# A change to a kernel

A Trainium2 kernel in raw Bass. Each change is traced through the code before it is run; then its result is given, and at the end why.

## The inputs

From the reference program:

~~~python
kernel_name = 'mk_prb_d1_jaxref_r8_5cb91b'
~~~

The reference program's inputs, by name, type and shape:

~~~text
L0_attn_x: float32 [16, 256, 128]
L0_attn_Wq: float32 [128, 128]
L0_attn_bq: float32 [128]
L0_attn_Wk: float32 [128, 128]
L0_attn_bk: float32 [128]
L0_attn_Wv: float32 [128, 128]
L0_attn_bv: float32 [128]
L0_attn_Wo: float32 [128, 128]
L0_attn_bo: float32 [128]
L0_attn_rel_k: float32 [257, 8]
L0_attn_rel_v: float32 [257, 8]
L0_ffn_W1: float32 [512, 128]
L0_ffn_b1: float32 [512]
L0_ffn_W2: float32 [128, 512]
L0_ffn_b2: float32 [128]
~~~

## The kernel

This version passes the check below. Parts that the changes do not touch are left out, as marked.

~~~python
import math
from contextlib import ExitStack
import numpy as np
import concourse.bass as bass
from concourse import mybir
F32 = mybir.dt.float32
F16 = mybir.dt.float16
BF16 = mybir.dt.bfloat16
U32 = mybir.dt.uint32
ALU = mybir.AluOpType
ACT = mybir.ActivationFunctionType
X_AXIS = mybir.AxisListType.X
B, S, D = 16, 256, 128
H = 16
HD = D // H
M = 128
NREL = 2 * M + 1
FF = 4 * D
P = 128
TOK = B * S
KH = S // P
FT = FF // P
G, HH = 4, 4
PARTS = 3
KR = PARTS * 32
QN = 32
NQB = S // QN
J, Q0 = 4, 8
BG = B // 8
UNITS = B
COLS = H * QN
CH = 4
NCH = TOK // (CH * P)
VD = HH * HD
VC = 2 * VD + 1
RC = 2 * HD + 1
QH = QN // 2
LO = COLS // 2
REL_PARTS = (4, 4, 4, 4, 5, 5, 6)
EW = 2 * S - 1 - 24
ESTART = EW - S
EWIN = S + Q0 - 1
PAD = S - 1 - M
NU = 2 * S - P
LN_EPS = 1e-5
Q_EPS = 1e-5
SCALE = 1.0 / math.sqrt(HD)
def wait(eng, sem, value):
    if isinstance(value, int) and value <= 0:
        return
    eng.wait_ge(sem, value)
def layer_kernel(nc, x, wqT, bq, wkT, bk, wvT, bv, woT, bo, rel_kT, rel_v, w1T, b1, w2T, b2, out):
    ctx = ExitStack()
    with ctx:
        def sb(name, shape, dt):
            return ctx.enter_context(nc.sbuf_tensor(name, shape, dt))
        def sem(name):
            return ctx.enter_context(nc.semaphore(name))
        q_dram = nc.dram_tensor("q_dram", (2, D, TOK), F16, kind="Internal").ap()
        relv_dram = nc.dram_tensor("relv_dram", (2 * S, HD), F32, kind="Internal").ap()
        y_dram = nc.dram_tensor("y_dram", (P, TOK // P, D), F32, kind="Internal").ap()
        identf = sb("identf", [P, P], F32)
        identb = sb("identb", [P, P], BF16)
        negid = sb("negid", [P, P], BF16)
        sel = sb("sel", [P, QN], F16)
        hmask = sb("hmask", [P, HH], F32)
        kst = sb("kst", [KR, G, TOK], F16)
        e4 = sb("e4", [KR, EW], F16)
        qbd = sb("qbd", [KR, 2, G, HH, J * 8 * Q0], F16)
        qrel = sb("qrel", [KR, H, J, 8 * Q0], F16)
        qrel_by_q = sb("qrel_by_q", [KR, 4, Q0, H * J, 2], F16)
        v_sb = sb("v_sb", [P, TOK // P, G, VC], F16)
        gv = sb("gv", [P, NU, RC], F16)
        ewin = sb("ewin", [KR, EWIN], F16)
# ... lines 75 to 79 left out
        at = [0]
# ... lines 81 to 95 left out
        q_hi, q_lo = carve([TOK], F16), carve([TOK], F16)
# ... lines 97 to 116 left out
        bcol = sb("bcol", [P, 2 + FT], F32)
# ... lines 118 to 137 left out
        ps_s = ctx.enter_context(nc.psum_tensor("ps_s", [P, 2, KH, COLS], F32))
        ps_t = ctx.enter_context(nc.psum_tensor("ps_t", [P, 512], F32))
        ps_o = ctx.enter_context(nc.psum_tensor("ps_o", [P, 512], F32))
        ps_r = ctx.enter_context(nc.psum_tensor("ps_r", [P, 512], F32))
        ps_y = ctx.enter_context(nc.psum_tensor("ps_y", [P, 512], F32))
        q_out = [sem(f"q_out{i}") for i in range(BG)]
        q_in = [sem(f"q_in{i}") for i in range(BG)]
        qrel_in, by_q_ready = sem("qrel_in"), sem("by_q_ready")
        kst_in, kst_last, y_out = sem("kst_in"), sem("kst_last"), sem("y_out")
        build_first(nc, locals())
        build_main(nc, locals())
def query_source(v, s, bg):
    return v["q_dram"].rearrange("s (h d) (a n c) -> s a h d n c", d=HD, a=BG, n=NQB)[1 if s == 2 else 0, bg]
def load_rel_queries(eng, v, qb, bg):
    for s in range(PARTS):
        src = query_source(v, s, bg)
        for k in range(4):
            rows = slice(32 * s + HD * k, 32 * s + HD * k + HD)
            own = src.rearrange("h d n c -> d h n c")[:, :, bass.ds(qb, 1), 64 * k:64 * k + 64][:, :, 0, :]
            eng.dma_start(v["qrel"][rows, :, k, :], own).then_inc(v["qrel_in"], 16)
def load_queries(eng, v, qb, bg):
    for s in range(PARTS):
        src = query_source(v, s, bg)
        for k in range(4):
            rows = slice(32 * s + HD * k, 32 * s + HD * k + HD)
            own = src.rearrange("(g k) d n c -> k d g n c", k=HH)[k, :, :, bass.ds(qb, 1), :][:, :, 0, :]
            eng.dma_start(v["qbd"][rows, bg, :, k, :], own).then_inc(v["q_in"][bg], 16)
def stack_keys(eng, v, i, signal):
    cols = bass.ds(i * (2 * CH * P), 2 * CH * P)
    for g in range(G):
        for s, part in enumerate(("k_hi", "k_lo", "k_hi")):
            eng.dma_start(v["kst"][32 * s:32 * s + 32, g, cols], v[part][32 * g:32 * g + 32, cols]).then_inc(signal, 16)
def save_rest(eng, v, i):
    own = bass.ds(i * (2 * CH), 2 * CH)
    eng.dma_start(v["y_dram"][:, own, :], v["x_sb"][:, own, :]).then_inc(v["y_out"], 16)
def build_first(nc, v):
    x, out = v["x"], v["out"]
    q_dram, relv_dram, y_dram = v["q_dram"], v["relv_dram"], v["y_dram"]
    w16, hf, xT16, bhl, pick = v["w16"], v["hf"], v["xT16"], v["bhl"], v["pick"]
    x_sb, xn, xT, hid = v["x_sb"], v["xn"], v["xT"], v["hid"]
    q_hi, q_lo, k_hi, k_lo = v["q_hi"], v["q_lo"], v["k_hi"], v["k_lo"]
    kst, e4, v_sb, gv, gvraw, eraw = v["kst"], v["e4"], v["v_sb"], v["gv"], v["gvraw"], v["eraw"]
    wqkv, bvb, bobb, bo2b, onesf, bcol = v["wqkv"], v["bvb"], v["bobb"], v["bo2b"], v["onesf"], v["bcol"]
# ... lines 181 to 184 left out
    ps_s, ps_t, ps_o, ps_r, ps_y = v["ps_s"], v["ps_t"], v["ps_o"], v["ps_r"], v["ps_y"]
    ps_f = ps_s[:, 1, 1, :]
    ctx = ExitStack()
    with ctx:
        def sem(name):
            return ctx.enter_context(nc.semaphore(name))
# ... lines 191 to 196 left out
        var_ready, rstd_ready, xn_ready = sem("var_ready"), sem("rstd_ready"), sem("xn_ready")
        xnT_ready, xT_ready = sem("xnT_ready"), sem("xT_ready")
        q_ready, k_ready, v_ready = sem("q_ready"), sem("k_ready"), sem("v_ready")
        qhi_ready, khi_ready, qlo_ready, klo_ready = sem("qhi_ready"), sem("khi_ready"), sem("qlo_ready"), sem("klo_ready")
        v_copied, h_ready, hid_used, f_ready, y_ready = sem("v_copied"), sem("h_ready"), sem("hid_used"), sem("f_ready"), sem("y_ready")
        hhi_ready, hlo_ready, xhi_ready, xlo_ready = sem("hhi_ready"), sem("hlo_ready"), sem("xhi_ready"), sem("xlo_ready")
        bias_ready = sem("bias_ready")
        q_out, kst_in, y_out = v["q_out"], v["kst_in"], v["y_out"]
        block = ctx.enter_context(nc.Block())
        x_t = x.rearrange("b (h p) d -> p (b h) d", p=P)
        def loop(eng, body):
            for i in range(NCH // 2):
                body(i, i == NCH // 2 - 1)
        def tiles(i, p, n=CH):
            return bass.ds(i * (2 * n) + p * n, n)
        def by_pair(t):
            return t.rearrange("p (m x q y) -> p m x q y", m=NQB * J, x=B // 2, y=2)
        def save_queries(eng, bg):
            eng.wait_ge(qlo_ready, NCH // 2 * (bg + 1))
            for s, src in enumerate((q_hi, q_lo)):
                eng.dma_start(q_dram[s].rearrange("p (a m c) -> a p m c", a=BG, m=NQB * J)[bg],
                              src.rearrange("p (m a c) -> p m a c", a=BG, m=NQB * J)[:, :, bg, :]).then_inc(q_out[bg], 16)
        @block.sync
        def _(sp):
            half = TOK // P // 2
            sp.dma_start(x_sb[:, 0:CH, :], x_t[:, 0:CH, :]).then_inc(x_in[0], 16)
            sp.dma_start(x_sb[:, CH:2 * CH, :], x_t[:, CH:2 * CH, :]).then_inc(x_in[1], 16)
            sp.dma_start(wqkv[:, 0, :], v["wqT"]).then_inc(w_in, 16)
            sp.dma_start(wqkv[:, 1, :], v["wkT"]).then_inc(w_in, 16)
            sp.dma_start(wqkv[:, 2, :], v["wvT"]).then_inc(w_in, 16)
            sp.dma_start(bcol[:, 0:1], v["bq"].rearrange("(p o) -> p o", o=1)).then_inc(w_in, 16)
            sp.dma_start(bcol[:, 1:2], v["bk"].rearrange("(p o) -> p o", o=1)).then_inc(w_in, 16)
            with nc.allow_non_contiguous_dma(reason="512 bias values"):
                sp.dma_start(bcol[:, 2:2 + FT], v["b1"].rearrange("(t p) -> p t", p=P)).then_inc(w_in, 16)
            for t, src in ((bvb, "bv"), (bobb, "bo"), (bo2b, "b2")):
                sp.dma_start(t, v[src].rearrange("(o d) -> o d", o=1).to_broadcast([P, D])).then_inc(w_in, 16)
            sp.dma_start(x_sb[:, 2 * CH:half, :], x_t[:, 2 * CH:half, :]).then_inc(x_in[2], 16)
            sp.dma_start(x_sb[:, half:, :], x_t[:, half:, :]).then_inc(x_in[3], 16)
            sp.dma_start(relv_dram[0:PAD, :], v["rel_v"][0:1, :].to_broadcast([PAD, HD])).then_inc(relv_out, 16)
            sp.dma_start(relv_dram[PAD:PAD + NREL, :], v["rel_v"][:, :]).then_inc(relv_out, 16)
            sp.dma_start(relv_dram[PAD + NREL:2 * S, :],
                         v["rel_v"][NREL - 1:NREL, :].to_broadcast([2 * S - PAD - NREL, HD])).then_inc(relv_out, 16)
            sp.wait_ge(relv_out, 48)
            win = bass.AP(tensor=relv_dram.tensor, offset=0, ap=[[HD, P], [1, NU * HD]])
            sp.dma_start(gvraw.rearrange("p u d -> p (u d)"), win).then_inc(gv_in, 16)
            sp.wait_ge(pads_ready, 2)
            for s in range(PARTS):
                for j in range(J):
                    r0, c0 = 32 * s + HD * j, PAD - 24 + 8 * j
                    sp.dma_start(eraw[r0:r0 + HD, c0:c0 + NREL], v["rel_kT"]).then_inc(e_in, 16)
            for half, (i0, i1) in enumerate(((0, NCH // 4), (NCH // 4, NCH // 2 - 1))):
                for i in range(i0, i1):
                    sp.wait_ge(klo_ready, 2 * i + 2)
                    stack_keys(sp, v, i, kst_in)
                    sp.wait_ge(y_ready, 2 * i + 2)
                    save_rest(sp, v, i)
                if half == 0:
                    save_queries(sp, 0)
            sp.wait_ge(q_out[0], 32)
            sp.wait_ge(zero_q, 2)
            load_rel_queries(sp, v, 0, 0)
            load_queries(sp, v, 0, 0)
            save_queries(sp, 1)
        @block.scalar
        def _(act):
            act.dma_start(w1_sb[:, 0, :], v["w1T"]).then_inc(ff_in, 16)
            act.dma_start(w1_sb[:, 1, :].rearrange("p (t n) -> p t n", t=FT),
                          v["w2T"].rearrange("(t p) n -> p t n", p=P)).then_inc(ff_in, 16)
            with nc.allow_non_contiguous_dma(reason="end rows of rel_k"):
                for end in range(2):
                    src = bass.AP(tensor=v["rel_kT"].tensor, offset=end * (NREL - 1), ap=[[0, KR // HD], [NREL, HD], [1, 1]])
                    act.dma_start(rcol[:, end:end + 1], src).then_inc(pad_in, 16)
            def copy_xT(c, p):
                act.wait_ge(xnT_ready, c + 1)
                wait(act, v_ready, c - 1)
                nc.scalar.activation(xT[:, p, :], ps_t[:, :], ACT.Copy).then_inc(xT_ready, 1)
                nc.scalar.activation(xT16[:, p, 0, :], ps_t[:, :], ACT.Copy).then_inc(xhi_ready, 1)
            def hidden(c, f):
                act.wait_ge(h_ready, c * FT + f + 1)
                wait(act, hlo_ready, c * FT + f - 1)
                nc.scalar.activation(hf[:, f % 2, :], ps_s[:, 0, f % 2, :], ACT.Relu, bias=bcol[:, 2 + f:3 + f])
                wait(act, hid_used, (c - 1) * FT + f + 1)
                nc.scalar.activation(hid[:, 0, f, :], ps_s[:, 0, f % 2, :], ACT.Relu,
                                     bias=bcol[:, 2 + f:3 + f]).then_inc(hhi_ready, 1)
            copy_xT(0, 0)
            act.wait_ge(w_in, 144)
            def body(i, last):
                for p in range(2):
                    c = 2 * i + p
                    act.wait_ge(q_ready, c + 1)
                    for b in range(2):
                        dst = by_pair(q_hi)[:, :, bass.ds(2 * i + p, 1), :, b]
                        ins = nc.scalar.activation(dst[:, :, 0, :], ps_o[:, S * b:S * b + S].rearrange("p (m q) -> p m q", q=Q0),
                                                   ACT.Identity, bias=bcol[:, 0:1])
                    ins.then_inc(qhi_ready, 1)
                    if not (last and p == 1):
                        copy_xT(c + 1, 1 - p)
                    hidden(c, 0)
                    hidden(c, 1)
                    act.wait_ge(k_ready, c + 1)
                    nc.scalar.activation(k_hi[:, tiles(i, p, CH * P)], ps_r[:, :], ACT.Identity,
                                         bias=bcol[:, 1:2]).then_inc(khi_ready, 1)
                    hidden(c, 2)
                    hidden(c, 3)
            loop(act, body)
        @block.gpsimd
        def _(pool):
            nc.gpsimd.memset(identf[:, :], 0.0).then_inc(zero_ready, 1)
            nc.gpsimd.memset(onesf, 1.0).then_inc(ones_ready, 1)
            nc.gpsimd.memset(neghalf[:, :], -0.5).then_inc(ones_ready, 1)
            pool.wait_ge(zero_ready, 1)
            nc.gpsimd.affine_select(out=identf[:, :], in_=identf[:, :], compare_op=ALU.not_equal, fill=1.0, base=0,
                                    pattern=[[-1, P]], channel_multiplier=1).then_inc(ident_ready, 1)
            pool.wait_ge(ones_ready, 2)
            def inverse_deviation(c, p):
                pool.wait_ge(var_ready, c + 1)
                nc.gpsimd.tensor_tensor(rstd[:, p, :], vare[:, p, :], neghalf[:, :], ALU.pow).then_inc(rstd_ready, 1)
            def hidden_low(c, f):
                pool.wait_ge(hhi_ready, c * FT + f + 1)
                nc.gpsimd.tensor_tensor(hid[:, 1, f, :], hf[:, f % 2, :], hid[:, 0, f, :], ALU.subtract).then_inc(hlo_ready, 1)
            inverse_deviation(0, 0)
            inverse_deviation(1, 1)
            nc.gpsimd.memset(v["qbd"][:, :, :, :, :].rearrange("p s g h c -> p (s g h c)").bitcast(F32), 0.0).then_inc(zero_q, 1)
            def body(i, last):
                for p in range(2):
                    if not last:
                        inverse_deviation(2 * i + p + 2, p)
                    for f in range(FT):
                        hidden_low(2 * i + p, f)
                    if isinstance(i, int) and i + p == 0:
                        nc.gpsimd.memset(v["qrel"][:, :, :, :].rearrange("p h j c -> p (h j c)").bitcast(F32), 0.0).then_inc(zero_q, 1)
            loop(pool, body)
        @block.vector
        def _(dve):
            done = [0]
            def step(ins):
                done[0] = done[0] + 1
                ins.then_inc(dve_step, 1)
                dve.wait_ge(dve_step, done[0])
            def statistics(i, p, c):
                for t in range(CH):
                    last = nc.vector.bn_stats(stats[:, p, t, :], x_sb[:, bass.ds(i * 2 * CH + p * CH + t, 1), :][:, 0, :])
                step(last)
                st, m = stats[:, p, :, :], mv[:, p, :, :]
                nc.vector.tensor_tensor(m[:, :, 0], st[:, :, 1], st[:, :, 4], ALU.add)
                nc.vector.tensor_tensor(m[:, :, 1], st[:, :, 1], st[:, :, 4], ALU.subtract)
                step(nc.vector.tensor_tensor(m[:, :, 2], st[:, :, 2], st[:, :, 5], ALU.add))
                nc.vector.tensor_scalar(m[:, :, 0], m[:, :, 0], 0.5, None, ALU.mult)
                nc.vector.tensor_scalar(m[:, :, 2], m[:, :, 2], 1.0 / D, LN_EPS, ALU.mult, ALU.add)
                step(nc.vector.tensor_tensor(m[:, :, 1], m[:, :, 1], m[:, :, 1], ALU.mult))
                nc.vector.scalar_tensor_tensor(out=vare[:, p, :], in0=m[:, :, 1], scalar=0.25, in1=m[:, :, 2],
                                               op0=ALU.mult, op1=ALU.add).then_inc(var_ready, 1)
# ... lines 349 to 383 left out
            nc.vector.tensor_tensor(bhl[32:64, 0, :], bo2b[32:64, :], bhl[32:64, 0, :], ALU.subtract)
            nc.vector.tensor_tensor(bhl[32:64, 1, :], bvb[32:64, :], bhl[32:64, 1, :], ALU.subtract).then_inc(bias_ready, 1)
            dve.wait_ge(xhi_ready, 1)
            nc.vector.tensor_tensor(xT16[:, 0, 1, :], ps_t[:, :], xT16[:, 0, 0, :], ALU.subtract).then_inc(xlo_ready, 1)
            dve.wait_ge(pad_in, 32)
            mid = PAD + M
            nc.vector.tensor_copy(eraw[:, 0:mid], rcol[:, 0:1].to_broadcast([KR, mid])).then_inc(pads_ready, 1)
            nc.vector.tensor_copy(eraw[:, mid:], rcol[:, 1:2].to_broadcast([KR, EW - mid])).then_inc(pads_ready, 1)
            start = done[0]
            def body(i, last):
                done[0] = start + i * 6
                for p in range(2):
                    c = 2 * i + p
                    dve.wait_ge(qhi_ready, c + 1)
                    for b in range(2):
                        lo, hi = (by_pair(t)[:, :, bass.ds(2 * i + p, 1), :, b][:, :, 0, :]
                                  for t in (q_lo, q_hi))
                        ins = nc.vector.scalar_tensor_tensor(
                            out=lo, in0=ps_o[:, S * b:S * b + S].rearrange("p (m q) -> p m q", q=Q0),
                            scalar=bcol[:, 0:1], in1=hi, op0=ALU.add, op1=ALU.subtract)
                    ins.then_inc(qlo_ready, 1)
                    if not last:
                        statistics(i + 1, p, c + 2)
                    if not (last and p == 1):
                        dve.wait_ge(xhi_ready, c + 2)
                        nc.vector.tensor_tensor(xT16[:, 1 - p, 1, :], ps_t[:, :], xT16[:, 1 - p, 0, :],
                                                ALU.subtract).then_inc(xlo_ready, 1)
                    if not (isinstance(i, int) and c == 0):
                        add_hidden(c - 1, bass.ds(i * (2 * CH) + (p * CH - CH), CH))
                    dve.wait_ge(khi_ready, c + 1)
                    nc.vector.scalar_tensor_tensor(
                        out=k_lo[:, tiles(i, p, CH * P)], in0=ps_r[:, :], scalar=bcol[:, 1:2],
                        in1=k_hi[:, tiles(i, p, CH * P)], op0=ALU.add, op1=ALU.subtract).then_inc(klo_ready, 1)
                    if not last:
                        normalize(i + 1, p, c + 2)
                    dve.wait_ge(v_ready, c + 1)
                    v4 = ps_y[:, :].rearrange("p (t g e) -> p t g e", t=CH, g=G)
                    v_hi = v_sb[:, tiles(i, p), :, 0:VD]
                    nc.vector.tensor_copy(v_hi, v4).then_inc(v_copied, 1)
                    dve.wait_ge(v_copied, 2 * c + 1)
                    nc.vector.tensor_tensor(v_sb[:, tiles(i, p), :, VD + 1:VC], v4, v_hi,
                                            ALU.subtract).then_inc(v_copied, 1)
                    if isinstance(i, int) and i == 0 and p == 1:
                        dve.wait_ge(e_in, 16 * PARTS * J)
                        nc.vector.tensor_copy(e4[:, :], eraw[:, :]).then_inc(tab_ready, 1)
                        dve.wait_ge(tab_ready, 1)
                        nc.vector.tensor_tensor(e4[32:64, :], eraw[32:64, :], e4[32:64, :], ALU.subtract)
                        rel_v_table(0)
                    if last:
                        rel_v_table(1 + p)
            def add_hidden(c, own):
                dve.wait_ge(f_ready, c + 1)
                nc.vector.tensor_tensor(x_sb[:, own, :], ps_f.rearrange("p (t n) -> p t n", t=CH),
                                        x_sb[:, own, :], ALU.add).then_inc(y_ready, 1)
# ... lines 438 to 461 left out
        def _(pe):
            def transpose(c, p):
                pe.wait_ge(xn_ready, c + 1)
                wait(pe, xlo_ready, c)
                for t in range(CH):
                    ins = nc.tensor.transpose(ps_t[:, P * t:P * t + P], xn[:, p, t, :], identf[:, :])
                ins.then_inc(xnT_ready, 1)
# ... lines 469 to 480 left out
            def down(c):
                wait(pe, y_ready, c)
                for f in range(FT):
                    pe.wait_ge(hlo_ready, c * FT + f + 1)
                    for t in range(CH):
                        for x in range(2):
                            ins = nc.tensor.matmul(ps_f[:, P * t:P * t + P], hid[:, x, f, P * t:P * t + P],
                                                   w16[:, 1, P * f:P * f + P], start=(f == 0 and x == 0 and t == 0),
                                                   stop=False, skip_group_check=True)
                    ins.then_inc(hid_used, 1)
                add_bias(ps_f, 0).then_inc(f_ready, 1)
            def add_bias(bank, which):
                return nc.tensor.matmul(bank.rearrange("p (t n) -> p t n", t=CH), pick[0:64, :],
                                        bhl[0:64, which, :].rearrange("p (o n) -> p o n", o=1).to_broadcast([64, CH, D]),
                                        start=False, stop=True, skip_group_check=True)
            def body(i, last):
                for p in range(2):
                    c = 2 * i + p
                    pe.wait_ge(xT_ready, c + 1)
                    wait(pe, qlo_ready, c)
                    nc.tensor.matmul(ps_o[:, :], wqkv[:, 0, :], xT[:, p, :], start=True, stop=True).then_inc(q_ready, 1)
                    if not (last and p == 1):
                        transpose(c + 1, 1 - p)
                    if isinstance(i, int) and c == 0:
                        pe.wait_ge(wq_ready, 1)
                    pe.wait_ge(xlo_ready, c + 1)
                    up(c, p, 0)
                    up(c, p, 1)
                    if not (isinstance(i, int) and c == 0):
                        down(c - 1)
                    wait(pe, klo_ready, c)
                    nc.tensor.matmul(ps_r[:, :], wqkv[:, 1, :], xT[:, p, :], start=True, stop=True).then_inc(k_ready, 1)
                    up(c, p, 2)
                    up(c, p, 3)
                    wait(pe, v_copied, 2 * c)
                    if isinstance(i, int) and c == 0:
                        pe.wait_ge(bias_ready, 1)
                    for t in range(CH):
                        nc.tensor.matmul(ps_y[:, P * t:P * t + P], xT[:, p, P * t:P * t + P], wqkv[:, 2, :],
                                         start=(t == 0), stop=False, skip_group_check=True)
                    add_bias(ps_y[:, :], 1).then_inc(v_ready, 1)
            loop(pe, body)
            down(NCH - 1)
def build_main(nc, v):
    q_dram, q_out = v["q_dram"], v["q_out"]
    kst, e4, qbd, qrel, qrel_by_q, v_sb, gv, probs = v["kst"], v["e4"], v["qbd"], v["qrel"], v["qrel_by_q"], v["v_sb"], v["gv"], v["probs"]
    s0, p32, rsum = v["s0"], v["p32"], v["rsum"]
    attT, xr, mx, mcol = v["attT"], v["xr"], v["mx"], v["mcol"]
    obd2, gwin, ewin = v["obd2"], v["gwin"], v["ewin"]
    rden, rmask, obd, rrden, hmask, sel = v["rden"], v["rmask"], v["obd"], v["rrden"], v["hmask"], v["sel"]
    identb, negid = v["identb"], v["negid"]
    ps_s, ps_o, ps_r, ps_y = v["ps_s"], v["ps_o"], v["ps_r"], v["ps_y"]
# ... lines 533 to 535 left out
    y_ps = ps_y[:, 0:8 * QN].rearrange("p (b q) -> p b q", b=8)
    NDMA = PARTS * 4
    qrel_words = qrel[:, :, :, :].rearrange("p h j c -> p (h j c)").bitcast(U32)
    by_q_words = qrel_by_q[:, :, :, :, :].rearrange("p x q m y -> p (x q m y)").bitcast(U32)
    BY_Q = ((), (), (), (0,), (1,), (2,), (), (3,))
    y_dram, out, identf, ps_t = v["y_dram"], v["out"], v["identf"], v["ps_t"]
    OUT_PARTS = [(bg, qh) for qh in range(KH) for bg in range(BG)]
    NT = TOK // P
    y_sb = v["big"][:, 0:NT * D].rearrange("p (t n) -> p t n", n=D)
    y_v, y_src = (t.rearrange("p (b h) d -> p h b d", h=KH) for t in (y_sb, y_dram))
    at = NT * D
# ... lines 547 to 551 left out
    ALL = NQB * UNITS
    ctx = ExitStack()
    with ctx:
        def sem(name):
            return ctx.enter_context(nc.semaphore(name))
# ... lines 557 to 563 left out
        rsum_ready, gwin_ready, ewin_ready = sem("rsum_ready"), sem("gwin_ready"), sem("ewin_ready")
# ... lines 565 to 572 left out
        def loop(eng, body):
            for qb in range(NQB):
                body(qb, qb == NQB - 1)
        def unit(qb, k):
            if k < 0 and isinstance(qb, int) and qb == 0:
                return None
            return (qb - 1, k + UNITS) if k < 0 else (qb, k)
        def pair_words(x, q, n):
            src = qrel_words.rearrange("p (m x q) -> p x q m", m=H * J, x=4)[:, x, q:q + n, :]
            dst = by_q_words.rearrange("p (x q m) -> p x q m", x=4, q=Q0)[:, x, q:q + n, :]
            return src, dst
        @block.gpsimd
        def _(pool):
            def half_pair(x, half):
                src, dst = pair_words(x, Q0 // 2 * half, Q0 // 2)
                nc.gpsimd.tensor_copy(dst, src).then_inc(by_q_ready, 1)
            def body(qb, last):
                for k in range(UNITS):
                    n = UNITS * qb + k
                    for x in BY_Q[k % 8] if not (last and k >= 8) else ():
                        su = qb * BG + k // 8 + 1
                        pool.wait_ge(qrel_in, (su + 1) * (16 * NDMA))
                        pool.wait_ge(scores_ready, 8 * (su - 1) + 2 * x + 2)
                        pool.wait_ge(maxT_ready, n + 1)
                        half_pair(x, 0)
                        pool.wait_ge(half_copied, n + 2)
                        pool.wait_ge(scores_ready, n + 2)
                        half_pair(x, 1)
            loop(pool, body)
        @block.sync
        def _(sp):
            save_rest(sp, v, NCH // 2 - 1)
            stack_keys(sp, v, NCH // 2 - 1, v["kst_last"])
            def body(qb, last):
                for bg in range(BG):
                    su = qb * BG + bg
                    if isinstance(qb, int) and qb == 0:
                        if bg == 0:
                            continue
                        sp.wait_ge(q_out[bg], 32)
                    sp.wait_ge(by_q_ready, 8 * su)
                    load_rel_queries(sp, v, qb, bg)
                    wait(sp, scores_ready, 8 * (su - 1))
                    load_queries(sp, v, qb, bg)
            loop(sp, body)
            sp.wait_ge(max_ready, ALL)
            sp.dma_start(wo_sb, v["woT"]).then_inc(wo_in, 16)
            sp.wait_ge(rel_ready, 4 * NQB - 2)
            for m, (bg, qh) in enumerate(OUT_PARTS):
                sp.dma_start(y_v[:, qh, 8 * bg:8 * bg + 8, :], y_src[:, qh, 8 * bg:8 * bg + 8, :]).then_inc(y_in[m], 16)
            for m, (bg, qh) in enumerate(OUT_PARTS):
                sp.wait_ge(y_sum_ready, 2 * (m + 1))
                sp.dma_start(out_t[qh, :, 8 * bg:8 * bg + 8, :], y_v[:, qh, 8 * bg:8 * bg + 8, :]).then_inc(y_sum_out, 16)
            sp.wait_ge(y_sum_out, 16 * len(OUT_PARTS))
        @block.tensor
        def _(pe):
            def scores(qb, k):
# ... lines 630 to 633 left out
                if k == 0:
                    pe.wait_ge(ewin_ready, qb + 1)
                if isinstance(qb, int) and qb == 0 and S * k == (NCH - 2) * CH * P:
                    pe.wait_ge(v["kst_last"], 16 * PARTS * G)
                for kh in range(KH):
                    wait(pe, (exp0_ready, exp_ready)[kh], UNITS * qb + k - 1)
                    bank = ps_s[:, k % 2, kh, :]
                    for g in range(G):
                        rhs = qbd[:, k // 8, g, :, :].rearrange("p h (j x q y) -> p (h j) x q y", j=J, x=4, y=2)[:, :, k % 8 // 2, :, k % 2]
                        nc.tensor.matmul(bank[:, P * g:P * g + P], kst[:, g, S * k + P * kh:S * k + P * kh + P], rhs,
                                         start=(g == 0), stop=False, skip_group_check=True)
                    for q in range(Q0):
                        rhs = qrel_by_q[:, k % 8 // 2, q, :, k % 2]
                        lhsT = ewin[:, P * kh + Q0 - 1 - q:P * kh + Q0 - 1 - q + P]
                        ins = nc.tensor.matmul(bank.rearrange("p (m q) -> p m q", q=Q0)[:, :, q], lhsT, rhs,
                                               start=False, stop=(q == Q0 - 1), skip_group_check=True)
                    ins.then_inc((half_ready, scores_ready)[kh], 1)
            def pv(qb, k):
                n = UNITS * qb + k
                pe.wait_ge(hi_ready, n + 1)
                pe.wait_ge(lo_ready, KH * (n + 1))
                wait(pe, obd_ready, n)
                for g in range(G):
                    for kh in range(KH):
                        hi, lo = (probs[:, k // 8, x, kh, k % 8, P * g:P * g + P] for x in range(2))
                        val = v_sb[:, KH * k + kh, g, :]
                        nc.tensor.matmul(o_ps[:, g, :], hi, val[:, 0:VD + 1], start=(g == 0 and kh == 0), stop=False,
                                         skip_group_check=True)
                        nc.tensor.matmul(o_ps[:, g, 0:VD], hi, val[:, VD + 1:VC], start=False, stop=False,
                                         skip_group_check=True)
                        ins = nc.tensor.matmul(o_ps[:, g, :], lo, val[:, 0:VD + 1], start=False,
                                               stop=(g == G - 1 and kh == KH - 1), skip_group_check=True)
                ins.then_inc(pv_ready, 1)
            def transposed(qb, k):
                pe.wait_ge(obd_lo_ready, UNITS * qb + k + 1)
                if k % 8 == 0:
                    wait(pe, oT_copied, BG * qb + k // 8)
                for x in range(2):
                    ins = nc.tensor.matmul(y_ps[:, k % 8, :], obd2[:, k % 2, x, :, :, :].rearrange("p g h d -> p (g h d)"), sel[:, :],
# ... lines 673 to 727 left out
            def body(qb, last):
                for k in range(UNITS):
                    n = UNITS * qb + k
                    pe.wait_ge(max_ready, n + 1)
                    wait(pe, mcol_ready, n)
                    for g in range(G):
                        ins = nc.tensor.transpose(ps_tb[:, g, :], mx[:, P * g:P * g + P], identb[:, :])
                    ins.then_inc(maxT_ready, 1)
                    if k < UNITS - 1:
                        scores(qb, k + 1)
                    elif not last:
                        scores(qb + 1, 0)
                    if unit(qb, k - 3):
                        pv(*unit(qb, k - 3))
                    pe.wait_ge(mcol_ready, n + 1)
                    for kh in range(KH):
                        for g in range(G):
                            ins = nc.tensor.matmul(ps_s[:, k % 2, kh, P * g:P * g + P],
                                                   mcol[:, k % 2, g:g + 1].to_broadcast([P, P]), negid[:, :],
                                                   start=False, stop=(g == G - 1), skip_group_check=True)
                        ins.then_inc((shifted0, shifted)[kh], 1)
                    if unit(qb, k - 5):
                        transposed(*unit(qb, k - 5))
                    relative_step(qb, k)
# ... lines 752 to 779 left out
        def _(act):
            def copy_oT(qb, bg):
                act.wait_ge(oT_ready, 8 * (BG * qb + bg + 1))
                nc.scalar.activation(attT[:, 8 * bg:8 * bg + 8, bass.ds(qb * QN, QN)], y_ps[:, :, :],
                                     ACT.Copy).then_inc(oT_copied, 1)
            def copy_half(qb, k):
                n = UNITS * qb + k
                act.wait_ge(half_ready, n + 1)
                wait(act, max_ready, n)
                nc.scalar.activation(s0[:, :], ps_s[:, k % 2, 0, :], ACT.Copy).then_inc(half_copied, 1)
# ... lines 790 to 816 left out
            def body(qb, last):
                for k in range(UNITS):
                    if unit(qb, k - 1):
                        exponentials(*unit(qb, k - 1))
                    if unit(qb, k - 5):
                        high_outputs(*unit(qb, k - 5))
                    if k == 13:
                        copy_oT(qb, 0)
                    if k == 5 and unit(qb, -1):
                        copy_oT(qb - 1, 1)
                    if unit(qb, k - 1):
                        high_part(*unit(qb, k - 1), 0)
                    if k < UNITS - 1:
                        copy_half(qb, k + 1)
                    elif not last:
                        copy_half(qb + 1, 0)
                    if unit(qb, k - 1):
                        high_part(*unit(qb, k - 1), 1)
                    if k == UNITS - 2 and not last:
                        act.wait_ge(scores_ready, UNITS * (qb + 1))
                        rel_k_window(qb + 1)
                    if 9 <= k < 9 + QN // 8:
                        piece = k - 9
                        if piece == 0 and unit(qb, -1):
                            act.wait_ge(rel_ready, 4 * qb)
                        first = QN - 8 - 8 * piece
                        for kh in range(KH):
                            win = gv[:, bass.ds(qb * -QN + (P * kh + S - QN + first), 8), :]
                            ins = nc.scalar.activation(gwin[:, kh, first:first + 8, :], win, ACT.Copy)
                        ins.then_inc(gwin_ready, 1)
            def rel_k_window(qb):
                nc.scalar.activation(ewin[:, :], e4[:, bass.ds(qb * -QN + (ESTART - Q0 + 1), EWIN)], ACT.Copy).then_inc(ewin_ready, 1)
            rel_k_window(0)
            copy_half(0, 0)
            loop(act, body)
            def components_together(m):
                for half in range(2):
                    act.wait_ge(d_ready, 2 * m + half + 1)
                    wait(act, relT_ready, 2 * (m - 1))
                    nc.scalar.activation(orel[:, m % 2, :, :, 4 * half:4 * half + 4],
                                         ps_s[:, 0, half, :].rearrange("p (d b h) -> p b h d", d=4, b=8),
                                         ACT.Copy).then_inc(orel_ready, 1)
            exponentials(NQB - 1, UNITS - 1)
            high_outputs(NQB - 1, UNITS - 5)
# ... lines 861 to 872 left out
        def _(dve):
            def maximum(qb, k):
                n = UNITS * qb + k
                dve.wait_ge(half_copied, n + 1)
                dve.wait_ge(scores_ready, n + 1)
                nc.vector.tensor_tensor(mx[:, :], s0[:, :], ps_s[:, k % 2, 1, :], ALU.max).then_inc(max_ready, 1)
            def low_part(qb, k, kh):
                dve.wait_ge((hi0_ready, hi_ready)[kh], UNITS * qb + k + 1)
                nc.vector.tensor_tensor(probs[:, k // 8, 1, kh, k % 8, :], p32[:, k % 2, kh, :],
                                        probs[:, k // 8, 0, kh, k % 8, :], ALU.subtract).then_inc(lo_ready, 1)
# ... lines 883 to 886 left out
            def by_query(x):
                src, dst = pair_words(x, 0, Q0)
                nc.vector.tensor_copy(dst, src).then_inc(by_q_ready, 2)
            def denominators(qb, k):
                dve.wait_ge(pv_ready, UNITS * qb + k + 1)
                nc.vector.reciprocal(rden[:, :], o_ps[:, :, VD]).then_inc(rden_ready, 1)
# ... lines 893 to 912 left out
            def divide_relative(qb, bg, half):
                done = 2 * (BG * qb + bg) + half + 1
                dve.wait_ge(rrden_ready, done)
                dve.wait_ge(rsum_ready, done)
                nc.vector.tensor_tensor(xr[:, bg, bass.ds(qb * QN + QH * half, QH), :], rsum[:, :, :],
                                        rrden[:, :].rearrange("p (q o) -> p q o", o=1).to_broadcast([P, QH, HD]),
                                        ALU.mult).then_inc(rel_copied, 1)
# ... lines 920 to 925 left out
            def body(qb, last):
                for k in range(UNITS):
                    n = UNITS * qb + k
                    dve.wait_ge(maxT_ready, n + 1)
                    wait(dve, shifted, n - 1)
                    nc.vector.tensor_reduce(mcol[:, k % 2, :], ps_tb, X_AXIS, ALU.max).then_inc(mcol_ready, 1)
                    if unit(qb, k - 4):
                        mask_outputs(*unit(qb, k - 4))
                    if unit(qb, k - 5):
                        low_outputs(*unit(qb, k - 5))
                    rel = relative_of(qb, k)
                    if rel:
                        sum_relative(*rel)
                    if unit(qb, k - 1):
                        low_part(*unit(qb, k - 1), 0)
                    if k < UNITS - 1:
                        maximum(qb, k + 1)
                    elif not last:
                        maximum(qb + 1, 0)
                    if unit(qb, k - 3):
                        denominators(*unit(qb, k - 3))
                    if unit(qb, k - 1):
                        low_part(*unit(qb, k - 1), 1)
                    if unit(qb, k - 3):
                        denominators_by_head(*unit(qb, k - 3))
                    rel = relative_of(qb, k - 1) if k else None
                    if rel:
                        divide_relative(*rel)
            dve.wait_ge(qrel_in, 16 * NDMA)
            for x in range(4):
                by_query(x)
            maximum(0, 0)
            loop(dve, body)
            def outputs(k):
                denominators(NQB - 1, k)
                denominators_by_head(NQB - 1, k)
                mask_outputs(NQB - 1, k)
            def sum_terms(m):
                bg, qh = OUT_PARTS[m]
                dve.wait_ge(oT_copied, (BG * NQB // KH, BG * NQB - 1 + bg)[qh])
                for half in range(2):
                    dve.wait_ge(relT_ready, 2 * m + half + 1)
                    wait(dve, out_ready, 2 * (m - 1))
                    b0 = 8 * bg + 4 * half
                    nc.vector.tensor_tensor(oT[:, m % 2, 4 * P * half:4 * P * half + 4 * P].rearrange("p (b q) -> p b q", b=4),
                                            ps_s[:, 1, half, :].rearrange("p (b q) -> p b q", b=4),
                                            attT[:, b0:b0 + 4, P * qh:P * qh + P], ALU.add).then_inc(oT_sum_ready, 1)
            def add_rest(m):
                bg, qh = OUT_PARTS[m]
# ... lines 975 to 1005 left out
def kernel(**inputs):
# ... lines 1007 to 1014 left out
    for name, short in names.items():
# ... lines 1016 to 1018 left out
        args[short] = nc.dram_tensor(f"in_{short}", a.shape, mybir.dt.from_np(a.dtype), kind="ExternalInput").ap()
    out = nc.dram_tensor("out", (B, S, D), F32, kind="ExternalOutput").ap()
# ... lines 1021 to 1024 left out
~~~

## The check

Each version is built for the chip and then run in the instruction-level simulator with its race detector on. The run must end, and the outputs must be finite and agree with the reference within bounds. A version can fail by a data race, a semaphore race, a deadlock, NaN or inf, wrong values, a read of memory that it has not written, or a refusal by the build. The simulator fills memory that was never written with NaN and refuses most reads of bytes that still belong to an earlier tile. The race detector takes semaphore waits and drains, with what follows from them, as order. Queue order serves between TensorE's matmuls and transposes, except in the row-tile case below; on another engine it does not order a compute instruction's write after an earlier compute instruction's read, whatever the distance. It also counts as data races, when nothing orders them, two engines on one PSUM bank and 32-partition quadrant, reads included; two matmuls from different row tiles of one tiling mode into one bank and quadrant; and two Pool instructions in which different Q7 cores both read or both write the same 16 partitions, the cores being counted from each operand's start partition. A wait on an engine's compute instruction covers its earlier compute instructions. Most reads of SBUF or PSUM bytes last written under another tensor's name are refused, padding included.

## Change 1, to the kernel above

~~~diff
--- before.py
+++ after.py
@@ -37,9 +37,9 @@
 QH = QN // 2
 LO = COLS // 2
 REL_PARTS = (4, 4, 4, 4, 5, 5, 6)
-EW = 2 * S - 1 - 24
+EW = 2 * S - J
 ESTART = EW - S
-EWIN = S + Q0 - 1
+EWIN = S + J * (Q0 - 1)
 PAD = S - 1 - M
 NU = 2 * S - P
 LN_EPS = 1e-5
@@ -57,6 +57,7 @@
         def sem(name):
             return ctx.enter_context(nc.semaphore(name))
         q_dram = nc.dram_tensor("q_dram", (2, D, TOK), F16, kind="Internal").ap()
+        qr_dram = nc.dram_tensor("qr_dram", (2, D, TOK), F16, kind="Internal").ap()
         relv_dram = nc.dram_tensor("relv_dram", (2 * S, HD), F32, kind="Internal").ap()
         y_dram = nc.dram_tensor("y_dram", (P, TOK // P, D), F32, kind="Internal").ap()
         identf = sb("identf", [P, P], F32)
@@ -66,9 +67,11 @@
         hmask = sb("hmask", [P, HH], F32)
         kst = sb("kst", [KR, G, TOK], F16)
         e4 = sb("e4", [KR, EW], F16)
-        qbd = sb("qbd", [KR, 2, G, HH, J * 8 * Q0], F16)
+        qbd = sb("qbd", [KR, 2, G, HH, 8 * QN], F16)
         qrel = sb("qrel", [KR, H, J, 8 * Q0], F16)
-        qrel_by_q = sb("qrel_by_q", [KR, 4, Q0, H * J, 2], F16)
+        by_q_room = sb("by_q_room", [P, 4 * Q0 * H * J * 2], F16)
+        qrel_by_q = by_q_room[0:KR, :].rearrange("p (x q m y) -> p x q m y", x=4, q=Q0, y=2)
+        q_nat = by_q_room[:, :].rearrange("p (i s n b q) -> p i s n b q", i=2, s=2, n=NQB, b=4)
         v_sb = sb("v_sb", [P, TOK // P, G, VC], F16)
         gv = sb("gv", [P, NU, RC], F16)
         ewin = sb("ewin", [KR, EWIN], F16)
@@ -141,23 +144,24 @@
         ps_r = ctx.enter_context(nc.psum_tensor("ps_r", [P, 512], F32))
         ps_y = ctx.enter_context(nc.psum_tensor("ps_y", [P, 512], F32))
         q_out = [sem(f"q_out{i}") for i in range(BG)]
+        nat_out = sem("nat_out")
         q_in = [sem(f"q_in{i}") for i in range(BG)]
         qrel_in, by_q_ready = sem("qrel_in"), sem("by_q_ready")
         kst_in, kst_last, y_out = sem("kst_in"), sem("kst_last"), sem("y_out")
         build_first(nc, locals())
         build_main(nc, locals())
-def query_source(v, s, bg):
-    return v["q_dram"].rearrange("s (h d) (a n c) -> s a h d n c", d=HD, a=BG, n=NQB)[1 if s == 2 else 0, bg]
+def query_source(t, s, bg):
+    return t.rearrange("s (h d) (a n c) -> s a h d n c", d=HD, a=BG, n=NQB)[1 if s == 2 else 0, bg]
 def load_rel_queries(eng, v, qb, bg):
     for s in range(PARTS):
-        src = query_source(v, s, bg)
+        src = query_source(v["qr_dram"], s, bg)
         for k in range(4):
             rows = slice(32 * s + HD * k, 32 * s + HD * k + HD)
             own = src.rearrange("h d n c -> d h n c")[:, :, bass.ds(qb, 1), 64 * k:64 * k + 64][:, :, 0, :]
             eng.dma_start(v["qrel"][rows, :, k, :], own).then_inc(v["qrel_in"], 16)
 def load_queries(eng, v, qb, bg):
     for s in range(PARTS):
-        src = query_source(v, s, bg)
+        src = query_source(v["q_dram"], s, bg)
         for k in range(4):
             rows = slice(32 * s + HD * k, 32 * s + HD * k + HD)
             own = src.rearrange("(g k) d n c -> k d g n c", k=HH)[k, :, :, bass.ds(qb, 1), :][:, :, 0, :]
@@ -172,7 +176,8 @@
     eng.dma_start(v["y_dram"][:, own, :], v["x_sb"][:, own, :]).then_inc(v["y_out"], 16)
 def build_first(nc, v):
     x, out = v["x"], v["out"]
-    q_dram, relv_dram, y_dram = v["q_dram"], v["relv_dram"], v["y_dram"]
+    q_dram, qr_dram, relv_dram, y_dram = v["q_dram"], v["qr_dram"], v["relv_dram"], v["y_dram"]
+    q_nat = v["q_nat"]
     w16, hf, xT16, bhl, pick = v["w16"], v["hf"], v["xT16"], v["bhl"], v["pick"]
     x_sb, xn, xT, hid = v["x_sb"], v["xn"], v["xT"], v["hid"]
     q_hi, q_lo, k_hi, k_lo = v["q_hi"], v["q_lo"], v["k_hi"], v["k_lo"]
@@ -197,10 +202,12 @@
         var_ready, rstd_ready, xn_ready = sem("var_ready"), sem("rstd_ready"), sem("xn_ready")
         xnT_ready, xT_ready = sem("xnT_ready"), sem("xT_ready")
         q_ready, k_ready, v_ready = sem("q_ready"), sem("k_ready"), sem("v_ready")
+        nat_hi_ready, nat_lo_ready = sem("nat_hi_ready"), sem("nat_lo_ready")
         qhi_ready, khi_ready, qlo_ready, klo_ready = sem("qhi_ready"), sem("khi_ready"), sem("qlo_ready"), sem("klo_ready")
         v_copied, h_ready, hid_used, f_ready, y_ready = sem("v_copied"), sem("h_ready"), sem("hid_used"), sem("f_ready"), sem("y_ready")
         hhi_ready, hlo_ready, xhi_ready, xlo_ready = sem("hhi_ready"), sem("hlo_ready"), sem("xhi_ready"), sem("xlo_ready")
         bias_ready = sem("bias_ready")
+        nat_out = v["nat_out"]
         q_out, kst_in, y_out = v["q_out"], v["kst_in"], v["y_out"]
         block = ctx.enter_context(nc.Block())
         x_t = x.rearrange("b (h p) d -> p (b h) d", p=P)
@@ -209,13 +216,24 @@
                 body(i, i == NCH // 2 - 1)
         def tiles(i, p, n=CH):
             return bass.ds(i * (2 * n) + p * n, n)
-        def by_pair(t):
-            return t.rearrange("p (m x q y) -> p m x q y", m=NQB * J, x=B // 2, y=2)
+        def own_residues(t, c, b):
+            return t.rearrange("p (n j x q y) -> p n j x q y", n=NQB, j=J, x=B // 2, y=2)[:, :, :, c, :, b]
+        def by_residue(b):
+            return ps_o[:, S * b:S * b + S].rearrange("p (n q j) -> p n j q", n=NQB, j=J)
+        def natural(t):
+            return t.rearrange("p (b n q) -> p n b q", b=2, q=QN)
         def save_queries(eng, bg):
             eng.wait_ge(qlo_ready, NCH // 2 * (bg + 1))
             for s, src in enumerate((q_hi, q_lo)):
-                eng.dma_start(q_dram[s].rearrange("p (a m c) -> a p m c", a=BG, m=NQB * J)[bg],
+                eng.dma_start(qr_dram[s].rearrange("p (a m c) -> a p m c", a=BG, m=NQB * J)[bg],
                               src.rearrange("p (m a c) -> p m a c", a=BG, m=NQB * J)[:, :, bg, :]).then_inc(q_out[bg], 16)
+        def save_natural(eng, i):
+            eng.wait_ge(nat_hi_ready, 2 * i + 2)
+            eng.wait_ge(nat_lo_ready, 2 * i + 2)
+            bg, part = i // BG, i % BG
+            for s in range(2):
+                dst = q_dram[s].rearrange("p (a n x c) -> a x p n c", a=BG, n=NQB, x=2)[bg, part]
+                eng.dma_start(dst, q_nat[:, i % 2, s, :, :, :].rearrange("p n b q -> p n (b q)")).then_inc(nat_out, 16)
         @block.sync
         def _(sp):
             half = TOK // P // 2
@@ -242,12 +260,13 @@
             sp.wait_ge(pads_ready, 2)
             for s in range(PARTS):
                 for j in range(J):
-                    r0, c0 = 32 * s + HD * j, PAD - 24 + 8 * j
+                    r0, c0 = 32 * s + HD * j, PAD - (J - 1) + j
                     sp.dma_start(eraw[r0:r0 + HD, c0:c0 + NREL], v["rel_kT"]).then_inc(e_in, 16)
             for half, (i0, i1) in enumerate(((0, NCH // 4), (NCH // 4, NCH // 2 - 1))):
                 for i in range(i0, i1):
                     sp.wait_ge(klo_ready, 2 * i + 2)
                     stack_keys(sp, v, i, kst_in)
+                    save_natural(sp, i)
                     sp.wait_ge(y_ready, 2 * i + 2)
                     save_rest(sp, v, i)
                 if half == 0:
@@ -255,7 +274,9 @@
             sp.wait_ge(q_out[0], 32)
             sp.wait_ge(zero_q, 2)
             load_rel_queries(sp, v, 0, 0)
+            sp.wait_ge(nat_out, 64)
             load_queries(sp, v, 0, 0)
+            save_natural(sp, NCH // 2 - 1)
             save_queries(sp, 1)
         @block.scalar
         def _(act):
@@ -285,14 +306,21 @@
                     c = 2 * i + p
                     act.wait_ge(q_ready, c + 1)
                     for b in range(2):
-                        dst = by_pair(q_hi)[:, :, bass.ds(2 * i + p, 1), :, b]
-                        ins = nc.scalar.activation(dst[:, :, 0, :], ps_o[:, S * b:S * b + S].rearrange("p (m q) -> p m q", q=Q0),
-                                                   ACT.Identity, bias=bcol[:, 0:1])
+                        ins = nc.scalar.activation(own_residues(q_hi, c, b), by_residue(b), ACT.Identity, bias=bcol[:, 0:1])
                     ins.then_inc(qhi_ready, 1)
+                    if p == 0 and i >= 2:
+                        act.wait_ge(nat_out, 32 * (i - 1))
+                    nc.scalar.activation(q_nat[:, i % 2, 0, :, 2 * p:2 * p + 2, :], natural(ps_o[:, :]),
+                                         ACT.Identity, bias=bcol[:, 0:1]).then_inc(nat_hi_ready, 1)
                     if not (last and p == 1):
                         copy_xT(c + 1, 1 - p)
                     hidden(c, 0)
                     hidden(c, 1)
+                    act.wait_ge(qlo_ready, c + 1)
+                    for b in range(2):
+                        ins = nc.scalar.activation(q_nat[:, i % 2, 1, :, 2 * p + b, :].rearrange("p n (q j) -> p n q j", j=J),
+                                                   own_residues(q_lo, c, b).rearrange("p n j q -> p n q j"), ACT.Copy)
+                    ins.then_inc(nat_lo_ready, 1)
                     act.wait_ge(k_ready, c + 1)
                     nc.scalar.activation(k_hi[:, tiles(i, p, CH * P)], ps_r[:, :], ACT.Identity,
                                          bias=bcol[:, 1:2]).then_inc(khi_ready, 1)
@@ -396,11 +424,9 @@
                     c = 2 * i + p
                     dve.wait_ge(qhi_ready, c + 1)
                     for b in range(2):
-                        lo, hi = (by_pair(t)[:, :, bass.ds(2 * i + p, 1), :, b][:, :, 0, :]
-                                  for t in (q_lo, q_hi))
-                        ins = nc.vector.scalar_tensor_tensor(
-                            out=lo, in0=ps_o[:, S * b:S * b + S].rearrange("p (m q) -> p m q", q=Q0),
-                            scalar=bcol[:, 0:1], in1=hi, op0=ALU.add, op1=ALU.subtract)
+                        lo, hi = (own_residues(t, c, b) for t in (q_lo, q_hi))
+                        ins = nc.vector.scalar_tensor_tensor(out=lo, in0=by_residue(b), scalar=bcol[:, 0:1], in1=hi,
+                                                             op0=ALU.add, op1=ALU.subtract)
                     ins.then_inc(qlo_ready, 1)
                     if not last:
                         statistics(i + 1, p, c + 2)
@@ -498,6 +524,7 @@
                     c = 2 * i + p
                     pe.wait_ge(xT_ready, c + 1)
                     wait(pe, qlo_ready, c)
+                    wait(pe, nat_hi_ready, c)
                     nc.tensor.matmul(ps_o[:, :], wqkv[:, 0, :], xT[:, p, :], start=True, stop=True).then_inc(q_ready, 1)
                     if not (last and p == 1):
                         transpose(c + 1, 1 - p)
@@ -522,7 +549,7 @@
             loop(pe, body)
             down(NCH - 1)
 def build_main(nc, v):
-    q_dram, q_out = v["q_dram"], v["q_out"]
+    q_out, nat_out = v["q_out"], v["nat_out"]
     kst, e4, qbd, qrel, qrel_by_q, v_sb, gv, probs = v["kst"], v["e4"], v["qbd"], v["qrel"], v["qrel_by_q"], v["v_sb"], v["gv"], v["probs"]
     s0, p32, rsum = v["s0"], v["p32"], v["rsum"]
     attT, xr, mx, mcol = v["attT"], v["xr"], v["mx"], v["mcol"]
@@ -536,7 +563,7 @@
     y_ps = ps_y[:, 0:8 * QN].rearrange("p (b q) -> p b q", b=8)
     NDMA = PARTS * 4
     qrel_words = qrel[:, :, :, :].rearrange("p h j c -> p (h j c)").bitcast(U32)
-    by_q_words = qrel_by_q[:, :, :, :, :].rearrange("p x q m y -> p (x q m y)").bitcast(U32)
+    by_q_words = v["by_q_room"][0:KR, :].bitcast(U32)
     BY_Q = ((), (), (), (0,), (1,), (2,), (), (3,))
     y_dram, out, identf, ps_t = v["y_dram"], v["out"], v["identf"], v["ps_t"]
     OUT_PARTS = [(bg, qh) for qh in range(KH) for bg in range(BG)]
@@ -610,6 +637,7 @@
                         if bg == 0:
                             continue
                         sp.wait_ge(q_out[bg], 32)
+                        sp.wait_ge(nat_out, 64 * (bg + 1))
                     sp.wait_ge(by_q_ready, 8 * su)
                     load_rel_queries(sp, v, qb, bg)
                     wait(sp, scores_ready, 8 * (su - 1))
@@ -639,13 +667,14 @@
                     wait(pe, (exp0_ready, exp_ready)[kh], UNITS * qb + k - 1)
                     bank = ps_s[:, k % 2, kh, :]
                     for g in range(G):
-                        rhs = qbd[:, k // 8, g, :, :].rearrange("p h (j x q y) -> p (h j) x q y", j=J, x=4, y=2)[:, :, k % 8 // 2, :, k % 2]
+                        rhs = qbd[:, k // 8, g, :, QN * (k % 8):QN * (k % 8) + QN]
                         nc.tensor.matmul(bank[:, P * g:P * g + P], kst[:, g, S * k + P * kh:S * k + P * kh + P], rhs,
                                          start=(g == 0), stop=False, skip_group_check=True)
                     for q in range(Q0):
                         rhs = qrel_by_q[:, k % 8 // 2, q, :, k % 2]
-                        lhsT = ewin[:, P * kh + Q0 - 1 - q:P * kh + Q0 - 1 - q + P]
-                        ins = nc.tensor.matmul(bank.rearrange("p (m q) -> p m q", q=Q0)[:, :, q], lhsT, rhs,
+                        first = P * kh + J * (Q0 - 1 - q)
+                        ins = nc.tensor.matmul(bank.rearrange("p (h q j) -> p h q j", q=Q0, j=J)[:, :, q, :], ewin[:, first:first + P],
+                                               rhs.rearrange("p (h j) -> p h j", j=J),
                                                start=False, stop=(q == Q0 - 1), skip_group_check=True)
                     ins.then_inc((half_ready, scores_ready)[kh], 1)
             def pv(qb, k):
@@ -845,7 +874,7 @@
                             ins = nc.scalar.activation(gwin[:, kh, first:first + 8, :], win, ACT.Copy)
                         ins.then_inc(gwin_ready, 1)
             def rel_k_window(qb):
-                nc.scalar.activation(ewin[:, :], e4[:, bass.ds(qb * -QN + (ESTART - Q0 + 1), EWIN)], ACT.Copy).then_inc(ewin_ready, 1)
+                nc.scalar.activation(ewin[:, :], e4[:, bass.ds(qb * -QN + (ESTART - J * (Q0 - 1)), EWIN)], ACT.Copy).then_inc(ewin_ready, 1)
             rel_k_window(0)
             copy_half(0, 0)
             loop(act, body)
@@ -953,6 +982,8 @@
                         divide_relative(*rel)
             dve.wait_ge(qrel_in, 16 * NDMA)
             for x in range(4):
+                if x % 2 == 0:
+                    dve.wait_ge(nat_out, 32 * (NCH // 2 - 1 + x // 2))
                 by_query(x)
             maximum(0, 0)
             loop(dve, body)
~~~

### Trace

1. Hunks in the diff's order.
- Constants: EW becomes 508, EWIN 284, ESTART 252.
- New DRAM tensor `qr_dram`. `qbd` keeps its size. `by_q_room` [128, 4096] F16 now backs both `qrel_by_q` and `q_nat`. New semaphore `nat_out`.
- `query_source` takes a tensor: relative queries come from `qr_dram`, the others from `q_dram`.
- Helpers `own_residues`, `by_residue`, `natural` and `save_natural` are added, and `save_queries` writes `qr_dram`.
- SP: `eraw` column offsets change, three `save_natural` calls go in the loop and one after it, and there is a wait of 64.
- ACT: `q_hi` is written by residue. There is a second read of `ps_o` into `q_nat`, a wait on `nat_out`, and a copy of `q_lo` into `q_nat`.
- DVE: the `q_lo` operands change layout.
- PE: a wait on `nat_hi_ready` is added before the q matmul.
- Main: `by_q_words`, a wait of 64*(bg+1), new `rhs`/output patterns in `scores`, a new window start, and DVE waits before `by_query`.

2. Do the relative-key indices still work? An `e4` row of block j holds rel[col - (PAD-3+j)]. The column for query 4q+j at key 0 is ESTART - 28 - 32qb + 4(7-q) = 252 - 32qb - 4q. Subtracting PAD-3+j gives 255 - PAD - 32qb - (4q+j), which is S-1-PAD minus the query. At qb=7 the window starts at 252-28-224 = 0. At qb=0 it ends at 224+284 = 508 = EW. The last `first` is 128+28 = 156, and 156+128 = 284 = EWIN. The pads split at 255 while the table rows start at 124..127 and end at 381..384, so each pad lies on its correct side. The indices close. The carve of `eraw` is left out.

3. Layouts. `own_residues` splits 4096 as 8*4*8*8*2 and fixes x=c, y=b, leaving [128,8,4,8]. `by_residue` splits 256 as n8 q8 j4, which gives the same shape. Each has three free dimensions. `qr_dram` as (a m c) = 2*32*64 matches the 64*k slices in `load_rel_queries`. The score output (h q j) = 16*8*4 addresses h*32+4q+j, which is natural query order, as the `qbd` slice of 32 also gives. `rhs` has 64 columns, viewed as 16*4. The shapes agree.

4. Natural queries. NCH=8, so i runs 0..3. `q_nat` is 2*2*8*4*32 = 4096 columns, and slot i%2 takes 2048. `natural` gives [128,8,2,32], matching `2*p:2*p+2`. `save_natural` has bg=i//2, part=i%2 and dst c=128 = 4 batches * 32, so two parts make 256 per (bg, n), which is what `query_source` reads. All bytes of a slot are written for both p before `nat_hi_ready` and `nat_lo_ready` reach 2i+2. Both views belong to `by_q_room`, so the name stays one, and partitions 96..127 are not read through `qrel_by_q`.

5. Does the added ACT read of `ps_o` keep clear of DVE? For c=0, PE writes `ps_o` and increments `q_ready`. ACT waits `q_ready` 1, reads both halves for `q_hi`, and the second carries `ins.then_inc(qhi_ready, 1)`. Its next instruction (at i=0 the `nat_out` wait is skipped) is `nc.scalar.activation(q_nat[:, i % 2, 0, :, 2 * p:2 * p + 2, :], natural(ps_o[:, :]), ...)`, which reads the whole bank, all 128 partitions.
DVE runs `dve.wait_ge(qhi_ready, c + 1)`, then two `scalar_tensor_tensor` with `in0=by_residue(b)`, which is `ps_o` again. It is [P,512] F32, one 2 KiB bank.

6. Is there an order between those two? DVE to ACT: ACT's `act.wait_ge(qlo_ready, c + 1)` comes only after the natural read, `copy_xT`, `hidden(c, 0)` and `hidden(c, 1)`. ACT to DVE: the natural read increments `nat_hi_ready`, whose printed waiters are PE (`wait(pe, nat_hi_ready, c)`) and SP, neither before DVE's read in the same c. The `qhi_ready` increment precedes the natural read, so it does not cover it. Nothing orders them. The Trainium skill's PSUM page says ScalarE and VectorE reading one bank and quadrant together collide, reads against reads included, and the check counts that pair. This is a data race at c=0, repeated for all eight chunks. The older code has ACT read `ps_o` only before `qhi_ready`, so the conflict is new.

7. Is the `ps_o` overwrite safe? PE waits `qlo_ready` c and `nat_hi_ready` c before writing chunk c. For c=1 both reads of chunk 0 are covered.

8. `nat_out` counts. Each i adds 32. At i=2, ACT waits 32. `save_natural(1)` needs `nat_hi_ready` and `nat_lo_ready` 4, both reached in i=1, p=1, and SP has no `nat_out` wait between the saves in its loop. So 64 may be in flight, and 32 can be met by one DMA of i=0 plus one of i=1. The Trainium skill's DMA page says completion is not FIFO per issuing engine, and it warns against two in-flight DMAs sharing one semaphore. The same holds for ACT's 64 at i=3 and DVE's 96 (128 issued). Main's wait of 128 is the full total and is sound. This is a semaphore race, met from i=2 on.

9. Deadlock? ACT at chunk c waits `qlo_ready` c+1. DVE produces it at the head of its body, needing only `qhi_ready`. The earlier DVE part of c-1 needs v_ready c, whose PE work needs h chunks that ACT already passed. PE's `nat_hi_ready` c needs ACT at c-1, whose `nat_out` wait at i=2 needs SP's save of i=0. That save sits after klo_ready 2 and before any wait on y_ready. No cycle appears.

10. New operands. ACT and DVE may read PSUM, and `q_nat` is F16 in SBUF, so no narrow PSUM write appears. The DMAs run SBUF to DRAM with contiguous 128-element runs. SBUF growth is small: `e4` and `ewin` gain a few dozen bytes each, plus `eraw` if its unseen carve follows EW.

11. Weighing. The indices, shapes and waits for completeness hold up. Two faults stand: the unordered ACT and DVE reads of the `ps_o` bank from chunk 0, and the partial `nat_out` waits from i=2. The first is met earlier, since ACT issues its natural read right after the increment that releases DVE and no wait lies between. The forecast is a data race on the PSUM bank of `ps_o`.

Verdict before the run: it fails with a data race (chance of passing: 4 in 100).

### Result

The version was refused by the build.

~~~text
AssertionError: scalar_tensor_tensor: in0 lowers to [[512, 128], [32, 8], [1, 4], [4, 8]], which has 3 free dimensions of more than one element; the compiler back end takes at most two besides the partition dimension (contiguous dimensions merge: slice or rearrange the operand so that they do, or issue one scalar_tensor_tensor per outer index) (the compiler back end: "ScalarTensorTensor instruction requires 2D or 3D inputs")
  line 151, in layer_kernel: build_first(nc, locals())
  line 357, in build_first: @block.vector
  line 471, in _: body(0, False)
  line 428, in body: ins = nc.vector.scalar_tensor_tensor(out=lo, in0=by_residue(b), scalar=bcol[:, 0:1], in1=hi,
~~~

## Trying a fix

The message names the DVE low part's `in0=by_residue(b)`. Its free dimensions, n step 32, j step 1 and q step 4, do not merge, and `scalar_tensor_tensor` takes two. Change 1 set this off with the residue order; step 3 compared only shapes. Putting q before j merges `in0` to [4,64],[1,4], but then `lo` and `hi` have steps 512, 2 and 128. Fixing j leaves `in0` one run of 64 at step 4 and `lo`, `hi` two dimensions, so one instruction per j serves all operands. ACT and SP were built before this refusal. Behind it stand steps 6 and 8: the natural `ps_o` read must precede the `qhi_ready` increment, and each `save_natural` must wait for the earlier saves' 32*i, so that later `nat_out` increments follow the counted ones.

~~~diff
--- before.py
+++ after.py
@@ -231,4 +231,5 @@
             eng.wait_ge(nat_hi_ready, 2 * i + 2)
             eng.wait_ge(nat_lo_ready, 2 * i + 2)
+            wait(eng, nat_out, 32 * i)
             bg, part = i // BG, i % BG
             for s in range(2):
@@ -306,11 +307,11 @@
                     c = 2 * i + p
                     act.wait_ge(q_ready, c + 1)
-                    for b in range(2):
-                        ins = nc.scalar.activation(own_residues(q_hi, c, b), by_residue(b), ACT.Identity, bias=bcol[:, 0:1])
-                    ins.then_inc(qhi_ready, 1)
                     if p == 0 and i >= 2:
                         act.wait_ge(nat_out, 32 * (i - 1))
                     nc.scalar.activation(q_nat[:, i % 2, 0, :, 2 * p:2 * p + 2, :], natural(ps_o[:, :]),
                                          ACT.Identity, bias=bcol[:, 0:1]).then_inc(nat_hi_ready, 1)
+                    for b in range(2):
+                        ins = nc.scalar.activation(own_residues(q_hi, c, b), by_residue(b), ACT.Identity, bias=bcol[:, 0:1])
+                    ins.then_inc(qhi_ready, 1)
                     if not (last and p == 1):
                         copy_xT(c + 1, 1 - p)
@@ -425,7 +426,8 @@
                     dve.wait_ge(qhi_ready, c + 1)
                     for b in range(2):
-                        lo, hi = (own_residues(t, c, b) for t in (q_lo, q_hi))
-                        ins = nc.vector.scalar_tensor_tensor(out=lo, in0=by_residue(b), scalar=bcol[:, 0:1], in1=hi,
-                                                             op0=ALU.add, op1=ALU.subtract)
+                        for j in range(J):
+                            lo, hi = (own_residues(t, c, b)[:, :, j, :] for t in (q_lo, q_hi))
+                            ins = nc.vector.scalar_tensor_tensor(out=lo, in0=by_residue(b)[:, :, j, :], scalar=bcol[:, 0:1], in1=hi,
+                                                                 op0=ALU.add, op1=ALU.subtract)
                     ins.then_inc(qlo_ready, 1)
                     if not last:
~~~

Eight instructions per chunk cover both batches and all four residues; the last still increments `qlo_ready` once. The `qhi_ready` increment now covers ACT's natural read, so DVE's reads follow it. SP waits for 0, 32, 64 and 96 before its four saves, each an exact total, and needs only DMA completions, so no cycle arises. The remaining risks are the `eraw` carve, left-out waits, and PE or main code that the refusal kept from being built. These weigh less than the closed faults. Chance of passing: 77 in 100.

The patched version passed the check.

The run confirms that the version with one `scalar_tensor_tensor` per j builds and passes in the simulator; it was not run on a chip. The patch cures the refused operand and keeps the residue layout. The text before the patch stopped a merge short: with q before j, `in0` has steps 32, 4 and 1 with counts 8, 8 and 4, and merges to the one run [1,256], not to [4,64],[1,4]. Its conclusion stands, because `lo` and `hi` would then keep three dimensions, with steps 512, 2 and 128. It gives up DVE's start before ACT's natural read, and overlap between successive saves; one `nat_out` semaphore per slot would be another place to mend. The reordered read and the wait on `nat_out` were not tested alone.

## Why change 1 failed

The deciding rule comes from the message: this instruction takes at most two free dimensions of more than one element after merging, and of two such dimensions the outer merges only if its step equals the inner step times the inner count. Before the change, `"p (m q) -> p m q"` read `ps_o` as one contiguous run, and `by_pair` left `lo` and `hi` two dimensions. ACT's `activation` on the same `by_residue` view was accepted, so the limit as quoted belongs to `scalar_tensor_tensor`.

On a chip. The build refuses this version, so no program exists and nothing reaches a chip.

The trace in hindsight. Step 3 visited the faulty operand and wrote "Each has three free dimensions", then closed on "The shapes agree". It took equal shapes for legal operands and wrote no steps. Its sentence is true of both views as written, but after merging only `by_residue` keeps three. Step 10 tested memory and dtype and never the dimension count per instruction.

The race of step 6 follows from the printed code, but a build refusal comes before any simulation, so it was ranked too high. The partial waits of step 8 also follow from the code. No run showed either fault. In the patched version ACT's natural read comes before the `qhi_ready` increment, and each save first waits for the full count of the earlier ones, so the later increments are ordered after those that the partial waits count.

To carry over. When a change alters the view of a `scalar_tensor_tensor` operand, write each operand's step and count, merge adjacent dimensions, and require at most two free dimensions, before ranking races, which the check can report only for a program that builds.
